# A change to a kernel

A Trainium2 kernel in raw Bass. Each change is traced through the code before it is run; then its result is given, and at the end why.

## The inputs

The reference program's inputs, by name, type and shape:

~~~text
L0_attn_hidden_states: float32 [16, 256, 128]
L0_attn_Wq: float32 [128, 128]
L0_attn_Wk: float32 [128, 128]
L0_attn_Wv: float32 [128, 128]
L0_attn_conv_q: float32 [128, 4]
L0_attn_conv_k: float32 [128, 4]
L0_attn_conv_v: float32 [128, 4]
L0_attn_Wb: float32 [4, 128]
L0_attn_Wmix: float32 [4, 128]
L0_attn_norm_w: float32 [32]
L0_attn_Wo: float32 [128, 128]
L0_ffn_Wq: float32 [128, 128]
L0_ffn_bq: float32 [128]
L0_ffn_Wk: float32 [128, 128]
L0_ffn_bk: float32 [128]
L0_ffn_Wv: float32 [128, 128]
L0_ffn_bv: float32 [128]
L0_ffn_Wo: float32 [128, 128]
L0_ffn_bo: float32 [128]
L0_ffn_gW: float32 [128, 8]
L0_ffn_gb: float32 [8]
L0_ffn_W1: float32 [8, 128, 256]
L0_ffn_b1: float32 [8, 256]
L0_ffn_W2: float32 [8, 256, 128]
L0_ffn_b2: float32 [8, 128]
L0_ffn_ln1_g: float32 [128]
L0_ffn_ln1_b: float32 [128]
L0_ffn_ln2_g: float32 [128]
L0_ffn_ln2_b: float32 [128]
L1_attn_w_in: float32 [128, 512]
L1_attn_conv_w: float32 [256, 1, 4]
L1_attn_conv_b: float32 [256]
L1_attn_w_B: float32 [256, 16]
L1_attn_w_C: float32 [16, 256]
L1_attn_w_out: float32 [256, 128]
L1_ffn_Wg: float32 [8, 128]
L1_ffn_W1: float32 [8, 256, 128]
L1_ffn_W2: float32 [8, 128, 256]
L1_ffn_W3: float32 [8, 256, 128]
L2_attn_w1: float32 [128, 128]
L2_attn_w2: float32 [128, 128]
L2_attn_v: float32 [128, 1]
L2_ffn_centroids: float32 [8, 128]
L2_ffn_ln_g: float32 [128]
L2_ffn_ln_b: float32 [128]
L2_ffn_w1: float32 [8, 128, 512]
L2_ffn_b1: float32 [8, 512]
L2_ffn_w2: float32 [8, 512, 128]
L2_ffn_b2: float32 [8, 128]
L3_attn_pos_embed: float32 [4, 256, 128]
L3_attn_W_Q: float32 [16, 128, 64]
L3_attn_b_Q: float32 [16, 64]
L3_attn_W_K: float32 [16, 128, 64]
L3_attn_b_K: float32 [16, 64]
L3_attn_W_V: float32 [16, 128, 64]
L3_attn_b_V: float32 [16, 64]
L3_attn_W_O: float32 [16, 64, 128]
L3_attn_b_O: float32 [128]
L3_ffn_gate_w: float32 [6, 128]
L3_ffn_gate_b: float32 [6]
L3_ffn_ew1: float32 [6, 128, 128]
L3_ffn_ew2: float32 [6, 128, 128]
L3_ffn_ew3: float32 [6, 128, 128]
L3_ffn_fc1: float32 [128, 128]
L3_ffn_fc2: float32 [128, 128]
L3_ffn_fc3: float32 [128, 128]
~~~

## The kernel

This version passes the check below. Parts that the changes do not touch are left out, as marked.

~~~python
from contextlib import ExitStack, contextmanager
import concourse.bass as bass
import numpy as np
from concourse import mybir
F32 = mybir.dt.float32
BF16 = mybir.dt.bfloat16
I32 = mybir.dt.int32
ALU = mybir.AluOpType
ACT = mybir.ActivationFunctionType
AX = mybir.AxisListType
P = 128
D = 128
BATCH = 16
SEQ = 256
TOK = BATCH * SEQ
BLK = TOK // P
GB = 4
GT = GB * P
GRP = TOK // GT
# ... lines 20 to 24 left out
        step = ctx.enter_context(nc.Fori(0, steps)) if steps > 1 else 0
# ... lines 26 to 35 left out
class Chain:
    def __init__(self, engine, sem):
        self.engine, self.sem, self.count = engine, sem, 0
    def __call__(self, instruction):
        self.count += 1
        instruction.then_inc(self.sem, 1)
        self.engine.wait_ge(self.sem, self.count)
class Memory:
    def __init__(self, nc, ctx):
        self.nc, self.ctx = nc, ctx
    def sb(self, name, shape, dt=F32):
        return self.ctx.enter_context(self.nc.sbuf_tensor(name, shape, dt))
    def psum(self, name, shape, dt=F32):
        return self.ctx.enter_context(self.nc.psum_tensor(name, shape, dt))
# ... lines 50 to 102 left out
WINDOW = 16
# ... lines 104 to 107 left out
        self.ident = mem.sb("ident", [P, P])
        self.ones = mem.sb("ones", [P, P])
        self.triu = mem.sb("triu", [P, P])
# ... lines 111 to 117 left out
        self.xnt = mem.sb("xn_ch", [P, TOK])
# ... lines 119 to 125 left out
        mem = Memory(nc, ctx)
        self.c, self.src, self.dst, self.dst_ch, self.gain, self.shift = c, src, dst, dst_ch, gain, shift
        self.combined, self.router, self.ready, self.banks = combined, router, ready, banks
        self.gate = mem.sb(name + "_gate", [P, 3, GB, D]) if combined else None
# ... lines 130 to 132 left out
        self.bias = mem.sb(name + "_bias", [P, GRP, GB])
# ... lines 134 to 180 left out
        y, spread = self.out(g), [P, GB, D]
# ... lines 182 to 263 left out
WAYS = 16
EXPONENT = 0x7F800000
GONE = 1e30
def experts(nc, c, st, name, src_ch, w_tok, n_exp, chunks, func, w1, w2, b1=None, w3=None, b2=None, residual=None, ready=(), spent=(),
            closing=None, late=(), out=None, fetch=(), fetched=None):
# ... lines 269 to 274 left out
        mem = Memory(nc, ctx)
# ... lines 276 to 281 left out
        py = [mem.psum(f"{name}_py{k}", [P, GB, D]) for k in range(2)]
# ... lines 283 to 470 left out
def top_two(nc, c, st, name, logits, gate_b, n_exp, w_tok, softmax, ready=()):
    with ExitStack() as ctx:
        mem = Memory(nc, ctx)
# ... lines 474 to 477 left out
        wide = [P, BLK, n_exp]
# ... lines 479 to 522 left out
CHUNK = 32
HEADS = 4
HD = 32
CPB = P // CHUNK
MATS = BLK * HEADS * CPB
NSEQ = GT // SEQ
# ... lines 529 to 544 left out
    TAPS = 4
# ... lines 546 to 552 left out
        mem = Memory(nc, ctx)
# ... lines 554 to 559 left out
        gate = mem.sb("gp_gate", [P, CH * SG, 2 * HEADS])
# ... lines 561 to 690 left out
def recur(nc, c, st, m, w_o, norm_w, inv, eps, fetch, fetched):
    with ExitStack() as ctx:
        mem = Memory(nc, ctx)
# ... lines 694 to 701 left out
        state = mem.sb("gr_state", [P, CPB, SG, P])
# ... lines 703 to 706 left out
        py = mem.psum("gr_py", [P, SG, P])
# ... lines 708 to 714 left out
        with phase(nc, names) as (block, _, sems):
# ... lines 716 to 838 left out
            def _(act):
# ... lines 840 to 854 left out
                def save_back(t):
                    act.wait_ge(back_ready, t + 1)
                    act.activation(by_seq[:, :, t, :], py[:, :, :].rearrange("p g (j i) -> p (g j) i", i=CHUNK), ACT.Copy,
                                   scale=norm_w[:, 0:1]).then_inc(back_saved, 1)
# ... lines 859 to 877 left out
            def _(dve):
                link = Chain(dve, dve_step)
                spread = [P, SG, P]
                by_head = lambda t: t.rearrange("p g (h x) -> p g h x", h=HEADS)
                wide = [P, SG, HEADS, HD]
# ... lines 883 to 904 left out
                def scale(t):
# ... lines 906 to 926 left out
            def _(pool):
                by_head = lambda t: t.rearrange("p g (h x) -> p g h x", h=HEADS)
                wide = [P, SG, HEADS, HD]
                def prepare(t):
# ... lines 931 to 938 left out
                    pool.tensor_tensor(by_head(v_rest[:, t % 3, :, :]), by_head(v_tok[:, t % 2, :, :]),
                                       m.v_keep[:, t, :, :].unsqueeze(3).to_broadcast(wide), ALU.mult).then_inc(in_ready, 1)
# ... lines 941 to 945 left out
        with phase(nc, names) as (block, _, (out_ready, out_saved_act, out_saved_dve)):
# ... lines 947 to 955 left out
            def _(act):
                for n in range(0, 8, 2):
                    act.wait_ge(out_ready, n + 1)
                    act.activation(st.s[:, 4 * n:4 * n + 4, :], banks[n][:, :, :], ACT.Copy).then_inc(out_saved_act, 1)
# ... lines 960 to 988 left out
def layers01(nc, c, st, a, landed):
    E, F = 8, 256
    U = E * F // P
    with ExitStack() as ctx:
        mem = Memory(nc, ctx)
# ... lines 994 to 1000 left out
        heads_fetched, ffn_fetched, x_fetched = (ctx.enter_context(nc.semaphore("l0_" + n))
                                                 for n in ("heads_fetched", "ffn_fetched", "x_fetched"))
        with ExitStack() as inner:
            mem = Memory(nc, inner)
            w3 = mem.sb("l0_w_qkv", [P, 3, P])
            taps = mem.sb("l0_taps", [P, 3, 4 * P])
# ... lines 1007 to 1026 left out
            ffn = [(gw[:, :], a["L0_ffn_gW"]), (gb[:, :], a["L0_ffn_gb"]), (norms[:, 0, :], a["L0_ffn_ln1_g"]),
# ... lines 1028 to 1030 left out
        INNER, STATES, TAPS = 256, 16, 4
        PARTS = INNER // P
        E1, H1 = 8, 256
        mem = Memory(nc, ctx)
        next_gw = mem.sb("l1f_gw", [P, E1])
# ... lines 1036 to 1048 stand in the diff
            mem = Memory(nc, inner)
            w_tok = mem.sb("l0f_w_tok", [P, BLK, E])
# ... lines 1051 to 1062 left out
        mem = Memory(nc, ctx)
# ... lines 1064 to 1066 left out
        ffn = [(w1[:, :, :], a["L1_ffn_W1"]), (w3[:, :, :], a["L1_ffn_W3"]), (w2[:, :, :], a["L1_ffn_W2"])]
        sent = nc.dram_tensor("l1x_sent", (TOK, D), F32, kind="Internal").ap()
# ... lines 1069 to 1075 stand in the diff
    HEADS, HD, ROW = 16, 8, 32
    QUADS = HEADS // 4
# ... lines 1078 to 1107 left out
    with ExitStack() as ctx:
        mem = Memory(nc, ctx)
# ... lines 1110 to 1125 left out
        with phase(nc, names, spent=[fetched]) as (block, _, sems):
# ... lines 1127 to 1142 left out
            def _(pool):
# ... lines 1144 to 1149 left out
                wide = [P, CPB, CHUNK, CHUNK]
# ... lines 1151 to 1249 left out
            def _(act):
                act.wait_ge(fetched, count)
                def save_q(n):
# ... lines 1253 to 1256 left out
                    act.activation(q[:, (n // QUADS) % 2, s, :], px[:, 0, :], ACT.Identity, bias=bq[:, s:s + 1]).then_inc(q_saved, 1)
                def exp(n):
# ... lines 1259 to 1262 left out
                    act.activation(prob[:, (n // 2) % 2, pair, :, :].rearrange("p g t s -> p g (t s)"),
                                   pst[:, :, :, :].rearrange("p g t s -> p g (t s)"), ACT.Exp, scale=SCALE).then_inc(exp_ready, 1)
                def save_z(n):
                    act.wait_ge(pz_ready, z_turn["pv", n] + 1)
                    act.activation(z[:, n % 2, :], pz[:, 0, :], ACT.Copy).then_inc(pz_free, 1)
# ... lines 1268 to 1271 left out
                def save_flip(b):
                    act.wait_ge(pz_ready, z_turn["flip", b] + 1)
                    act.activation(zt[:, :], pz[:, 0, :], ACT.Identity, bias=bv[:, 0:1]).then_inc(pz_free, 1)
# ... lines 1275 to 1289 left out
            def _(dve):
# ... lines 1291 to 1298 left out
                def highest(m):
# ... lines 1300 to 1304 left out
                    dve.tensor_reduce(to, ps[m % 2][:, :, :, :], AX.X, ALU.max, negate=True).then_inc(max_ready, 1)
# ... lines 1306 to 1338 left out
                        if what == "out":
                            add_out(n)
# ... lines 1341 to 1368 stand in the diff
        base = mem.sb("l1c_base", [P, E, T])
        thr = mem.sb("l1c_thr", [P, E, T])
        reached = mem.sb("l1c_reached", [P, E, T, BLK])
        part = mem.sb("l1c_part", [P, E, T])
        over = mem.sb("l1c_over", [P, E, T])
        kept = mem.sb("l1c_kept", [P, E])
# ... lines 1375 to 1393 stand in the diff
            def _(sp):
                for to, what in fetch:
                    sp.dma_start(to, what).then_inc(fetched, 16)
                sp.dma_start(sent.rearrange("(b p) d -> p b d", p=P), st.xn[:, :, :]).then_inc(kept_in_dram, 16)
                sp.dma_start(made.rearrange("(b p) d -> p b d", p=P), c.zero[:, 0:1, 0:D].to_broadcast([P, BLK, D])).then_inc(kept_in_dram, 16)
                sp.wait_ge(kept_in_dram, 32)
# ... lines 1400 to 1447 stand in the diff
                        for n in range(CH):
# ... lines 1449 to 1457 stand in the diff
                    pe.matmul(p_count[:, 0:E], c.ones[:, :], part[:, :, 0], start=True, stop=True)
                    pe.wait_ge(tie_ready, 1)
                    pe.matmul(p_before, c.ones[:, :], seen[:, :, :], start=True, stop=False)
                    pe.matmul(p_before, behind[:, :], tie[:, :, :], start=False, stop=True).then_inc(before_ready, 1)
                def first_places():
                    pe.wait_ge(lane_ready, 1)
                    pe.matmul(p_count[:, 0:E], c.triu[:, :], kept[:, :], start=True, stop=True).then_inc(first_ready, 1)
# ... lines 1465 to 1579 stand in the diff
                    if n + 1 < ROUNDS:
# ... lines 1581 to 1586 stand in the diff
                    if n + 1 < ROUNDS:
                        dve.scalar_tensor_tensor(thr[:, :, :], kept[:, :].unsqueeze(2).to_broadcast(rows), width[:, n:n + 1], base[:, :, :],
                                                 ALU.mult, ALU.add)
                    step(dve.scalar_tensor_tensor(low[:, :], kept[:, :], width[:, n:n + 1], low[:, :], ALU.mult, ALU.add))
                def find_ties():
                    step(dve.tensor_tensor(tie[:, :, :], score[:, :, :], low[:, :].unsqueeze(2).to_broadcast(spread), ALU.is_ge))
                    step(dve.tensor_scalar(low[:, :], low[:, :], width[:, ROUNDS - 1:ROUNDS], None, ALU.add))
# ... lines 1594 to 1600 stand in the diff
                    room = reached[:, :, 0, :]
                    dve.wait_ge(before_ready, 1)
                    step(dve.tensor_scalar(need[:, :], p_count[:, 0:E], -1.0, float(COUNT), ALU.mult, ALU.add))
                    step(dve.tensor_tensor(room, p_before, need[:, :].unsqueeze(2).to_broadcast(spread), ALU.is_lt))
                    step(dve.tensor_tensor(room, room, tie[:, :, :], ALU.mult))
                    step(dve.tensor_tensor(chosen[:, :, :], chosen[:, :, :], room, ALU.add))
# ... lines 1607 to 1618 stand in the diff
                    step(dve.tensor_scalar(seen[:, :, :], seen[:, :, :], -1.0, None, ALU.add))
                    step(dve.tensor_scalar(r.high[:, :, :], seen[:, :, :], float(P), None, ALU.is_ge))
                    for n in range(2, GB):
# ... lines 1622 to 1669 stand in the diff
        self.quarter = mem.sb("l1x_quarter", [P, GB])
# ... lines 1671 to 1673 left out
        self.piece = mem.sb("l1x_piece", [P, n_exp, BLK, 3], BF16)
def gathered_experts(nc, c, st, r, sent, made, E, chunks, w1, w3, w2, ready, landed, spent):
    V = 5
    with ExitStack() as ctx:
        mem = Memory(nc, ctx)
# ... lines 1679 to 1684 left out
        rows = mem.sb("l1x_rows", [P, E, GB, D])
# ... lines 1686 to 1693 left out
        py = mem.psum("l1x_py", [P, GB, D])
# ... lines 1695 to 1697 left out
        with phase(nc, gathers + names, spent=spent) as (block, _, sems):
# ... lines 1699 to 1728 left out
            def _(pe):
# ... lines 1730 to 1752 left out
                def down(e):
# ... lines 1754 to 1760 left out
                    ins.then_inc(y_ready, 1)
# ... lines 1762 to 1783 left out
            def _(dve):
                dve.wait_ge(*ready)
                link = Chain(dve, dve_step)
                def build(e):
                    if e >= 2:
                        dve.wait_ge(listed, e - 1)
                    wide = [P, BLK, GB]
# ... lines 1791 to 1810 left out
                def gate(u):
                    e, f = u // chunks, u % chunks
                    dve.wait_ge(act_ready, u + 1)
                    dve.wait_ge(h3_ready, u + 1)
                    if f == 0 and e >= 2:
                        dve.wait_ge(y_ready, e - 1)
                    dve.tensor_tensor(hidden[:, e % 2, f, :], ph3[u % 2][:, :], act_out[:, u % 2, :], ALU.mult).then_inc(hidden_ready, 1)
# ... lines 1818 to 1842 left out
def layer2_mix_and_choose(nc, c, st, band, w1, w2, v, ready, scores, chosen, slot, src_tok, sent, n_exp, count, spent):
# ... lines 1844 to 1849 left out
    PER = 8
    LEAD = 2
    TURNS = n_exp - 1
    ROUNDS = PER - 2
    T = WAYS - 1
    with ExitStack() as ctx:
        mem = Memory(nc, ctx)
        v_place = mem.sb("l2_v_place", [P, CHUNKS, WIDE])
        pick = mem.sb("l2_pick", [P, CHUNKS, KG])
        padded = mem.sb("l2_padded", [P, 2, WINDOW - 1 + SEQ])
        q = mem.sb("l2_q", [P, 2, SEQ])
        th = mem.sb("l2_tanh", [P, 2, WINDOW, SEQ])
        score = mem.sb("l2_score", [P, 2, SEQ])
# ... lines 1863 to 1871 left out
        biggest = mem.sb("l2c_biggest", [P, 1])
        bound = mem.sb("l2c_bound", [P, 1])
        index = mem.sb("l2c_index", [P, T])
        width = mem.sb("l2c_width", [P, ROUNDS])
        offsets = mem.sb("l2c_offsets", [P, ROUNDS, T])
        low = mem.sb("l2c_low", [P, 1])
        base = mem.sb("l2c_base", [P, T])
        thr = mem.sb("l2c_thr", [P, T])
        reached = mem.sb("l2c_reached", [P, T, BLK])
# ... lines 1881 to 1884 left out
        before = mem.sb("l2c_before", [P, BLK + 1])
        one = mem.sb("l2c_one", [P, n_exp * BLK])
        need = mem.sb("l2c_need", [P, 1])
# ... lines 1888 to 1891 left out
        p_count = mem.psum("l2c_count", [P, 4 * P])
# ... lines 1893 to 1925 left out
                def project(b):
                    if b >= 2:
                        pe.wait_ge(pq_saved, 2 * (b - 1))
                    x = st.xnt[:, b * SEQ:(b + 1) * SEQ]
                    pe.matmul(pp[b % 2][:, 0, :], w2[:, :], x, start=True, stop=True)
                    pe.matmul(pp[b % 2][:, 1, :], w1[:, :], x, start=True, stop=True).then_inc(proj_ready, 1)
# ... lines 1932 to 1963 left out
                def count_over(m, n):
                    e, s = divmod(CHUNKS * (m - LEAD) + n, PER)
                    if not 0 <= e < TURNS:
                        return
                    if s < ROUNDS:
                        pe.wait_ge(part_ready, (ROUNDS + 1) * e + s + 1)
                        pe.matmul(p_count[:, 0:T], c.ones[:, :], part[:, :], start=True, stop=True).then_inc(count_ready, 1)
                    elif s == ROUNDS:
                        pe.wait_ge(part_ready, (ROUNDS + 1) * (e + 1))
                        pe.matmul(p_count[:, 0:1], c.ones[:, :], part[:, 0:1], start=True, stop=True).then_inc(count_ready, 1)
                        pe.wait_ge(tie_ready, e + 1)
                        pe.matmul(p_before, c.ones[:, :], before[:, 0:BLK], start=True, stop=False)
                        pe.matmul(p_before, c.triu[:, :], tie[:, :], start=False, stop=True).then_inc(before_ready, 1)
# ... lines 1977 to 2021 left out
                def save_out(b):
                    act.wait_ge(out_ready, b + 1)
                    act.activation(st.s[:, 2 * b:2 * b + 2, :], po[:, :, :], ACT.Copy).then_inc(out_saved, 1)
# ... lines 2025 to 2078 left out
                def shift(g):
                    dve.wait_ge(score_turned, SET * (g + 1))
                    link(dve.tensor_reduce(small[:, :], pw[:, :, :], AX.X, ALU.max))
                    dve.tensor_tensor(prob[:, 2 * SET * g:2 * SET * (g + 1), :], pw[:, :, :],
                                      small[:, :].unsqueeze(2).to_broadcast([P, 2 * SET, WINDOW]), ALU.subtract).then_inc(shifted, 1)
                def share(g):
                    some = prob[:, 2 * SET * g:2 * SET * (g + 1), :]
                    dve.wait_ge(exp_ready, g + 1)
                    link(dve.tensor_reduce(small[:, :], some, AX.X, ALU.add))
                    link(dve.reciprocal(small[:, :], small[:, :]))
                    dve.tensor_tensor(some, some, small[:, :].unsqueeze(2).to_broadcast([P, 2 * SET, WINDOW]), ALU.mult)\
                       .then_inc(weight_ready, 1)
# ... lines 2091 to 2135 left out
                def count_back(e, s):
                    if s < ROUNDS:
                        dve.wait_ge(count_ready, (ROUNDS + 1) * e + s + 1)
                        step(dve.tensor_scalar(over[:, :], p_count[:, 0:T], count - 0.5, None, ALU.is_ge, ALU.add, accum_out=kept[:, :]))
                        if s + 1 < ROUNDS:
                            dve.scalar_tensor_tensor(thr[:, :], kept[:, 0:1].to_broadcast([P, T]), width[:, s:s + 1], base[:, :],
                                                     ALU.mult, ALU.add)
                        step(dve.scalar_tensor_tensor(low[:, :], kept[:, :], width[:, s:s + 1], low[:, :], ALU.mult, ALU.add))
# ... lines 2144 to 2186 left out
def layers23(nc, c, st, a, out, landed):
    E, F = 8, 512
# ... lines 2189 to 2191 left out
    with ExitStack() as ctx:
        mem = Memory(nc, ctx)
# ... lines 2194 to 2198 left out
        fetched, ffn_fetched = (ctx.enter_context(nc.semaphore("l2_" + n)) for n in ("fetched", "ffn_fetched"))
# ... lines 2200 to 2224 left out
        NEXT, HEADS, HD = 6, 16, 64
        PAIRS = HEADS // 2
        mem = Memory(nc, ctx)
# ... lines 2228 to 2231 left out
        next_fetched, next_ffn_fetched = (ctx.enter_context(nc.semaphore("l3_" + n)) for n in ("fetched", "ffn_fetched"))
# ... lines 2233 to 2253 left out
        mem = Memory(nc, ctx)
# ... lines 2255 to 2258 left out
def layer3_attention(nc, c, st, w, ready, fetch, fetched, spent):
    HEADS, HD = 16, 64
# ... lines 2261 to 2275 left out
        mem = Memory(nc, ctx)
# ... lines 2277 to 2418 left out
                def save_z(g):
                    b, n = g // PAIRS, g % PAIRS
                    act.wait_ge(z_ready, g + 1)
                    if b >= 2 and n == 0:
                        act.wait_ge(job_ready, turn_of["out", b - 2, 0] + 1)
                    act.activation(z[:, b % 2, n, :], pz[:, 0:SEQ], ACT.Identity, bias=bv[:, n:n + 1]).then_inc(z_saved, 1)
# ... lines 2425 to 2491 left out
        mem = Memory(nc, ctx)
        made = nc.dram_tensor("l2x_made", (TOK, D), F32, kind="Internal").ap()
        rows = mem.sb("l2x_rows", [P, BLK, D])
# ... lines 2495 to 2500 left out
        py = [inner.enter_context(nc.psum_tensor(f"l2x_py{n}", [P, GB, D], F32)) for n in range(2)]
# ... lines 2502 to 2630 left out
CH = SEQ // CHUNK
SG = BATCH // CPB
def gated_stack(nc, a, out):
    with ExitStack() as ctx:
        mem = Memory(nc, ctx)
        c, st = Constants(mem), State(mem)
# ... lines 2637 to 2642 left out
def rows(b, n=128):
# ... lines 2644 to 2722 left out
~~~

## The check

Each version is built for the chip and then run in the instruction-level simulator with its race detector on. The run must end, and the outputs must be finite and agree with the reference within bounds. A version can fail by a data race, a semaphore race, a deadlock, NaN or inf, wrong values, a read of memory that it has not written, or a refusal by the build. The simulator fills memory that was never written with NaN and refuses most reads of bytes that still belong to an earlier tile.

## Change 1, to the kernel above

~~~diff
--- before.py
+++ after.py
@@ -1036,13 +1036,16 @@
         score = mem.sb("l1f_score", [P, E1, BLK])
         next_fetched, next_ffn_fetched = (ctx.enter_context(nc.semaphore("l1_" + n)) for n in ("fetched", "ffn_fetched"))
         w_in = mem.sb("l1_w_in", [P, 2 * PARTS, P])
-        conv_w = mem.sb("l1_conv_w", [P, PARTS, TAPS])
+        taps = mem.sb("l1_taps", [P, P, PARTS, TAPS])
         conv_b = mem.sb("l1_conv_b", [P, PARTS])
-        w_b = mem.sb("l1_w_b", [P, PARTS, STATES])
-        w_c = mem.sb("l1_w_c", [STATES, PARTS, P])
+        w_b = mem.sb("l1_w_b", [P, PARTS, 2 * STATES])
+        w_c = mem.sb("l1_w_c", [3 * STATES, PARTS, P])
         w_out = mem.sb("l1_w_out", [P, PARTS, D])
-        next_fetch = [(next_gw[:, :], a["L1_ffn_Wg"]), (w_in[:, :, :], a["L1_attn_w_in"]), (conv_w[:, :, :], a["L1_attn_conv_w"]),
-                      (conv_b[:, :], a["L1_attn_conv_b"]), (w_b[:, :, :], a["L1_attn_w_B"]), (w_c[:, :, :], a["L1_attn_w_C"]),
+        next_fetch = [(next_gw[:, :], a["L1_ffn_Wg"]), (w_in[:, :, :], a["L1_attn_w_in"]),
+                      (taps[:, :, :, :].rearrange("p c n k -> p (c n k)"),
+                       a["L1_attn_conv_w"].rearrange("c n k -> (c n k)").unsqueeze(0).to_broadcast([P, INNER * TAPS])),
+                      (conv_b[:, :], a["L1_attn_conv_b"]), (w_b[:, :, 0:STATES], a["L1_attn_w_B"]),
+                      (w_c[0:STATES, :, :], a["L1_attn_w_C"]), (w_c[2 * STATES:, :, :], a["L1_attn_w_C"]),
                       (w_out[:, :, :], a["L1_attn_w_out"])]
         next_ready = (next_fetched, 16 * len(next_fetch))
         with ExitStack() as inner:
@@ -1069,7 +1072,7 @@
         made = nc.dram_tensor("l1x_made", (TOK, D), F32, kind="Internal").ap()
         r = Routes(mem, E1)
         chosen = mem.sb("l1f_chosen", [P, E1, BLK])
-        layer1_mix_and_choose(nc, c, st, (w_in, conv_w, conv_b, w_b, w_c, w_out), next_ready, ffn, next_ffn_fetched, [next_fetched],
+        layer1_mix_and_choose(nc, c, st, (w_in, taps, conv_b, w_b, w_c, w_out), next_ready, ffn, next_ffn_fetched, [next_fetched],
                               score, chosen, r, sent, made)
         gathered_experts(nc, c, st, r, sent, made, E1, H1 // P, w1, w3, w2, (next_ffn_fetched, 16 * len(ffn)), landed, [next_ffn_fetched])
 def attention16(nc, c, st, m, h, inv, eps, at, fetched, count):
@@ -1341,28 +1344,35 @@
 def layer1_mix_and_choose(nc, c, st, w, ready, fetch, fetched, spent, score, chosen, r, sent, made):
     INNER, STATES, TAPS = 256, 16, 4
     CH = INNER // P
-    PAD = TAPS - 1
     NSEQ = GT // SEQ
+    ROWS = 32
     E, T, ROUNDS = 8, 3, 12
     COUNT = TOK // E
     with ExitStack() as ctx:
         mem = Memory(nc, ctx)
-        w_in, conv_w, conv_b, w_b, w_c, w_out = w
-        padded = mem.sb("l1_padded", [P, 2, CH, NSEQ, PAD + SEQ])
-        conv = mem.sb("l1_conv", [P, 2, CH, NSEQ, SEQ])
-        zs = mem.sb("l1_zs", [P, 3, CH, GT])
-        decay = mem.sb("l1_decay", [STATES, SEQ])
-        drive = mem.sb("l1_drive", [STATES, 2, NSEQ, SEQ])
-        state = mem.sb("l1_state", [STATES, 2, NSEQ, SEQ])
+        w_in, taps, conv_b, w_b, w_c, w_out = w
+        w_x = mem.sb("l1_w_x", [P, CH, TAPS, P])
+        xc = mem.sb("l1_xc", [P, 2, CH, NSEQ, SEQ])
+        zs = mem.sb("l1_zs", [P, 2, CH, GT])
+        decay = mem.sb("l1_decay", [NSEQ * ROWS, SEQ])
+        drive = mem.sb("l1_drive", [NSEQ * ROWS, 2, SEQ])
+        state = mem.sb("l1_state", [NSEQ * ROWS, 2, SEQ])
         yz = mem.sb("l1_yz", [P, 2, CH, GT])
-        p_in = [mem.psum(f"l1_p_in{n}", [P, NSEQ, SEQ]) for n in range(2 * CH)]
-        p_b = mem.psum("l1_p_b", [STATES, NSEQ, SEQ])
-        p_y = mem.psum("l1_p_y", [P, GT])
+        p_x = [mem.psum(f"l1_p_x{n}", [P, NSEQ, SEQ]) for n in range(CH)]
+        p_z = mem.psum("l1_p_z", [P, GT])
+        p_b = mem.psum("l1_p_b", [NSEQ * ROWS, SEQ])
+        p_y = [mem.psum(f"l1_p_y{s}", [P, CH, SEQ]) for s in range(NSEQ)]
         p_count = mem.psum("l1c_count", [P, 4 * P])
         p_before = p_count[:, 2 * P:2 * P + E * BLK].rearrange("p (e b) -> p e b", e=E)
-        biggest = mem.sb("l1c_biggest", [P, 1])
-        bound = mem.sb("l1c_bound", [P, 1])
+        p_o = mem.psum("l1_p_o", [P, GB, D])
+        own = mem.sb("l1c_own", [P, E + 1])
+        top = mem.sb("l1c_top", [E + 1, 1])
+        diagonal = mem.sb("l1c_diagonal", [E + 1, E + 1])
+        tops = mem.sb("l1c_tops", [P, E + 1])
+        bound = tops[:, E:E + 1]
+        expo = mem.sb("l1s_expo", [P, E, BLK])
         index = mem.sb("l1c_index", [P, T])
+        unit = mem.sb("l1c_unit", [P, ROUNDS])
         width = mem.sb("l1c_width", [P, ROUNDS])
         offsets = mem.sb("l1c_offsets", [P, ROUNDS, T])
         low = mem.sb("l1c_low", [P, E])
@@ -1375,19 +1385,16 @@
         tie = mem.sb("l1c_tie", [P, E, BLK])
         seen = mem.sb("l1c_seen", [P, E, BLK])
         need = mem.sb("l1c_need", [P, E])
-        best = mem.sb("l1s_best", [P, E])
-        top = mem.sb("l1s_top", [P, E])
         fresh = mem.sb("l1s_fresh", [P, E, BLK])
         behind = mem.sb("l1s_behind", [P, P])
-        p_o = mem.psum("l1_p_o", [P, GB, D])
-        names = ["l1_" + n for n in ("set", "in_ready", "x_saved", "tap_ready", "z_saved", "dve_step", "conv_ready", "xc_ready",
+        names = ["l1_" + n for n in ("set", "taps_ready", "x_ready", "z_ready", "z_saved", "xc_ready",
                                      "b_ready", "drive_ready", "state_ready", "y_ready", "yz_ready", "o_ready", "o_saved", "row_set",
-                                     "biggest_ready", "bound_ready", "best_ready", "top_ready", "choose_step", "part_ready", "count_ready",
+                                     "own_ready", "own_turned", "diagonal_ready", "tops_ready", "choose_step", "part_ready", "count_ready",
                                      "tie_ready", "before_ready", "shifted", "exp_ready", "lane_ready", "first_ready", "share_ready",
                                      "sum_ready", "kept_in_dram")]
         with phase(nc, names, spent=spent) as (block, _, sems):
-            (set_, in_ready, x_saved, tap_ready, z_saved, dve_step, conv_ready, xc_ready, b_ready, drive_ready, state_ready,
-             y_ready, yz_ready, o_ready, o_saved, row_set, biggest_ready, bound_ready, best_ready, top_ready, choose_step, part_ready,
+            (set_, taps_ready, x_ready, z_ready, z_saved, xc_ready, b_ready, drive_ready, state_ready,
+             y_ready, yz_ready, o_ready, o_saved, row_set, own_ready, own_turned, diagonal_ready, tops_ready, choose_step, part_ready,
              count_ready, tie_ready, before_ready, shifted, exp_ready, lane_ready, first_ready, share_ready, sum_ready,
              kept_in_dram) = sems
             @block.sync
@@ -1400,48 +1407,61 @@
             @block.gpsimd
             def _(pool):
                 exact = dict(channel_multiplier=0, allow_small_or_imprecise_dtypes=True)
-                pool.memset(padded[:, :, :, :, :], 0.0).then_inc(set_, 1)
+                pool.wait_ge(*ready)
+                pool.memset(w_b[:, :, STATES:], 0.0).then_inc(taps_ready, 1)
+                for n in range(CH):
+                    pool.tensor_tensor(w_x[:, n, :, :], taps[:, :, n, :].rearrange("p c k -> p k c"), w_in[:, n, :].unsqueeze(1).to_broadcast([P, TAPS, P]), ALU.mult)\
+                        .then_inc(taps_ready, 1)
+                pool.iota(index[:, :], pattern=[[1, T]], base=1, **exact).then_inc(set_, 1)
+                for n in range(ROUNDS):
+                    pool.memset(unit[:, n:n + 1], 4.0 / (T + 1) ** (n + 1)).then_inc(set_, 1)
                 pool.memset(decay[:, :], 0.9).then_inc(set_, 1)
-                pool.iota(index[:, :], pattern=[[1, T]], base=1, **exact).then_inc(row_set, 1)
-                pool.wait_ge(biggest_ready, 1)
-                pool.partition_all_reduce(bound[:, :], biggest[:, :], P, bass.bass_isa.ReduceOp.max).then_inc(bound_ready, 1)
-                pool.wait_ge(best_ready, 1)
-                pool.partition_all_reduce(top[:, :], best[:, :], P, bass.bass_isa.ReduceOp.max).then_inc(top_ready, 1)
                 pool.memset(fresh[:, :, :], 1.0).then_inc(row_set, 1)
                 pool.iota(r.column[:, :], pattern=[[1, P]], base=0, **exact).then_inc(row_set, 1)
                 pool.iota(r.quarter[:, :], pattern=[[1, GB]], base=0, **exact).then_inc(row_set, 1)
                 pool.iota(r.number[:, :, 0], pattern=[[1, BLK]], base=0, **exact).then_inc(row_set, 1)
                 pool.iota(r.number[:, :, 1], pattern=[[0, BLK]], base=0, channel_multiplier=1, allow_small_or_imprecise_dtypes=True)\
                     .then_inc(row_set, 1)
-                pool.wait_ge(row_set, 6)
+                pool.wait_ge(row_set, 5)
                 pool.memset(fresh[:, :, 0:1], 0.0).then_inc(row_set, 1)
             @block.tensor
             def _(pe):
                 pe.wait_ge(*ready)
-                def project(g):
-                    for n in range(2 * CH):
-                        if g >= 1:
-                            if n < CH:
-                                pe.wait_ge(tap_ready, CH * (g - 1) + n + 1)
-                            else:
-                                pe.wait_ge(z_saved, CH * (g - 1) + n - CH + 1)
-                        pe.matmul(p_in[n][:, :, :], w_in[:, n, :], st.xnt[:, g * GT:(g + 1) * GT], start=True, stop=True)\
-                          .then_inc(in_ready, 1)
+                x_at = st.xnt[:, :].rearrange("p (s l) -> p s l", s=BATCH)
+                def convolve(g, n):
+                    if g == 0:
+                        pe.wait_ge(taps_ready, n + 2)
+                    else:
+                        pe.wait_ge(xc_ready, CH * (g - 1) + n + 1)
+                    for lag in range(TAPS):
+                        ins = pe.matmul(p_x[n][:, :, lag:], w_x[:, n, TAPS - 1 - lag, :],
+                                        x_at[:, g * NSEQ:(g + 1) * NSEQ, 0:SEQ - lag], start=(lag == 0), stop=(lag == TAPS - 1),
+                                        skip_group_check=True)
+                    ins.then_inc(x_ready, 1)
+                def project(g, n):
+                    if CH * g + n >= 1:
+                        pe.wait_ge(z_saved, CH * g + n)
+                    pe.matmul(p_z[:, :], w_in[:, CH + n, :], st.xnt[:, g * GT:(g + 1) * GT], start=True, stop=True).then_inc(z_ready, 1)
                 def drive_in(g):
                     if g >= 1:
                         pe.wait_ge(drive_ready, g)
                     for n in range(CH):
                         pe.wait_ge(xc_ready, CH * g + n + 1)
-                        ins = pe.matmul(p_b[:, :, :], w_b[:, n, :], conv[:, g % 2, n, :, :], start=(n == 0), stop=(n == CH - 1))
+                        for s in range(NSEQ):
+                            ins = pe.matmul(p_b[s * ROWS:(s + 1) * ROWS, :], w_b[:, n, :], xc[:, g % 2, n, s, :],
+                                            start=(n == 0), stop=(n == CH - 1), skip_group_check=True)
                     ins.then_inc(b_ready, 1)
-                def read_out(g, n):
-                    if n == 0:
-                        pe.wait_ge(state_ready, NSEQ * (g + 1))
-                    if CH * g + n >= 1:
-                        pe.wait_ge(yz_ready, CH * g + n)
-                    pe.matmul(p_y[:, :], w_c[:, n, :], state[:, g % 2, :, :], start=True, stop=True).then_inc(y_ready, 1)
+                def read_out(g):
+                    pe.wait_ge(state_ready, g + 1)
+                    if g >= 1:
+                        pe.wait_ge(yz_ready, NSEQ * g)
+                    for n in range(CH):
+                        for s in range(NSEQ):
+                            seq = slice(s * ROWS, s * ROWS + STATES)
+                            ins = pe.matmul(p_y[s][:, n, :], w_c[seq, n, :], state[seq, g % 2, :], start=True, stop=True)
+                    ins.then_inc(y_ready, 1)
                 def mix_out(g):
-                    pe.wait_ge(yz_ready, CH * (g + 1))
+                    pe.wait_ge(yz_ready, NSEQ * (g + 1))
                     if g >= 1:
                         pe.wait_ge(o_saved, g)
                     for j in range(GB):
@@ -1449,9 +1469,15 @@
                             ins = pe.matmul(p_o[:, j, :], yz[:, g % 2, n, j * P:(j + 1) * P], w_out[:, n, :],
                                             start=(n == 0), stop=(n == CH - 1))
                     ins.then_inc(o_ready, 1)
-                def count_over(r):
-                    if r < ROUNDS:
-                        pe.wait_ge(part_ready, r + 1)
+                def turn_own():
+                    pe.wait_ge(own_ready, 1)
+                    pe.transpose(p_count[0:E + 1, 0:P], own[:, :], c.ident[:, :]).then_inc(own_turned, 1)
+                def spread_tops():
+                    pe.wait_ge(diagonal_ready, 1)
+                    pe.matmul(p_count[:, P:P + E + 1], c.ones[0:E + 1, :], diagonal[:, :], start=True, stop=True).then_inc(tops_ready, 1)
+                def count_over(n):
+                    if n < ROUNDS:
+                        pe.wait_ge(part_ready, n + 1)
                         pe.matmul(p_count[:, 0:E * T], c.ones[:, :], part[:, :, :], start=True, stop=True).then_inc(count_ready, 1)
                 def settle_ties():
                     pe.wait_ge(part_ready, ROUNDS + 1)
@@ -1465,115 +1491,117 @@
                 def sums():
                     pe.wait_ge(share_ready, 1)
                     pe.matmul(p_count[:, 2 * E:3 * E], c.ones[:, :], need[:, :], start=True, stop=True).then_inc(sum_ready, 1)
-                for m in range(GRP + 3):
-                    count_over(2 * m)
+                project(0, 0)
+                turn_own()
+                spread_tops()
+                for m in range(GRP + 1):
                     if m < GRP:
-                        project(m)
-                    if 0 <= m - 2 < GRP:
-                        read_out(m - 2, 0)
-                    count_over(2 * m + 1)
-                    if 0 <= m - 1 < GRP:
-                        drive_in(m - 1)
+                        convolve(m, 0)
+                    if m >= 1:
+                        count_over(2 * m)
+                    if 1 <= m < GRP:
+                        project(m, 0)
+                    if m >= 1:
+                        read_out(m - 1)
+                    if m < GRP:
+                        convolve(m, 1)
+                    if m == GRP - 2:
+                        settle_ties()
                     if m == GRP - 1:
-                        settle_ties()
-                    if 0 <= m - 2 < GRP:
-                        read_out(m - 2, 1)
-                    if 0 <= m - 3 < GRP:
-                        mix_out(m - 3)
-                    if m == GRP:
                         first_places()
-                    if m == GRP + 2:
+                    if m == 0:
+                        count_over(0)
+                    if m < GRP:
+                        project(m, 1)
+                    if m >= 1:
+                        count_over(2 * m + 1)
+                    if m < GRP:
+                        drive_in(m)
+                    if m == 0:
+                        count_over(1)
+                    if m >= 1:
+                        mix_out(m - 1)
+                    if m == GRP - 1:
                         sums()
             @block.scalar
             def _(act):
                 act.wait_ge(*ready)
-                def save_x(g):
-                    for n in range(CH):
-                        act.wait_ge(in_ready, 2 * CH * g + n + 1)
-                        if g >= 2:
-                            act.wait_ge(conv_ready, CH * (g - 2) + n + 1)
-                            act.wait_ge(b_ready, g - 1)
-                        act.activation(padded[:, g % 2, n, :, PAD:], p_in[n][:, :, :], ACT.Copy).then_inc(x_saved, 1)
-                        act.activation(conv[:, g % 2, n, :, :], p_in[n][:, :, :], ACT.Copy, scale=conv_w[:, n, PAD:TAPS])\
-                           .then_inc(tap_ready, 1)
-                def save_z(g):
-                    for n in range(CH):
-                        act.wait_ge(in_ready, 2 * CH * g + CH + n + 1)
-                        if g >= 3:
-                            act.wait_ge(yz_ready, CH * (g - 3) + n + 1)
-                        act.activation(zs[:, g % 3, n, :].rearrange("p (a b) -> p a b", a=NSEQ), p_in[CH + n][:, :, :], ACT.Silu)\
-                           .then_inc(z_saved, 1)
-                def activate(g):
-                    for n in range(CH):
-                        act.wait_ge(conv_ready, CH * g + n + 1)
-                        act.activation(conv[:, g % 2, n, :, :], conv[:, g % 2, n, :, :], ACT.Silu, bias=conv_b[:, n:n + 1])\
-                           .then_inc(xc_ready, 1)
+                def save_z(g, n):
+                    act.wait_ge(z_ready, CH * g + n + 1)
+                    if g >= 2:
+                        act.wait_ge(yz_ready, NSEQ * (g - 1))
+                    act.activation(zs[:, g % 2, n, :], p_z[:, :], ACT.Silu).then_inc(z_saved, 1)
+                def activate(g, n):
+                    act.wait_ge(x_ready, CH * g + n + 1)
+                    if g >= 2:
+                        act.wait_ge(b_ready, g - 1)
+                    act.activation(xc[:, g % 2, n, :, :], p_x[n][:, :, :], ACT.Silu, bias=conv_b[:, n:n + 1]).then_inc(xc_ready, 1)
                 def save_drive(g):
                     act.wait_ge(b_ready, g + 1)
                     if g >= 2:
-                        act.wait_ge(state_ready, NSEQ * (g - 1))
-                    act.activation(drive[:, g % 2, :, :], p_b[:, :, :], ACT.Copy, scale=0.1).then_inc(drive_ready, 1)
+                        act.wait_ge(state_ready, g - 1)
+                    act.activation(drive[:, g % 2, :], p_b[:, :], ACT.Copy, scale=0.1).then_inc(drive_ready, 1)
                 def save_out(g):
                     act.wait_ge(o_ready, g + 1)
                     act.activation(st.s[:, g * GB:(g + 1) * GB, :], p_o[:, :, :], ACT.Copy).then_inc(o_saved, 1)
-                act.wait_ge(set_, 2)
-                for m in range(GRP + 3):
-                    if m < GRP:
-                        save_x(m)
-                        save_z(m)
+                act.wait_ge(shifted, 1)
+                act.activation(expo[:, :, :], expo[:, :, :], ACT.Exp).then_inc(exp_ready, 1)
+                for m in range(GRP + 2):
+                    if m == 0:
+                        save_z(0, 0)
                     if 0 <= m - 1 < GRP:
                         save_drive(m - 1)
+                    if 0 <= m - 2 < GRP:
+                        save_out(m - 2)
                     if m < GRP:
-                        activate(m)
-                    if 0 <= m - 3 < GRP:
-                        save_out(m - 3)
-                    if m == GRP + 1:
-                        act.wait_ge(shifted, 1)
-                        act.activation(score[:, :, :], score[:, :, :], ACT.Exp).then_inc(exp_ready, 1)
+                        activate(m, 0)
+                        if m >= 1:
+                            save_z(m, 0)
+                        activate(m, 1)
+                        save_z(m, 1)
             @block.vector
             def _(dve):
                 dve.wait_ge(*ready)
-                link = Chain(dve, dve_step)
-                def convolve(g, n):
-                    dve.wait_ge(x_saved, CH * g + n + 1)
-                    dve.wait_ge(tap_ready, CH * g + n + 1)
-                    out = conv[:, g % 2, n, :, :]
-                    for k in range(PAD):
-                        ins = dve.scalar_tensor_tensor(out, padded[:, g % 2, n, :, k:k + SEQ], conv_w[:, n, k:k + 1], out,
-                                                       ALU.mult, ALU.add)
-                        if k < PAD - 1:
-                            link(ins)
-                    ins.then_inc(conv_ready, 1)
+                step = Chain(dve, choose_step)
+                wide, spread, rows = [P, E, T, BLK], [P, E, BLK], [P, E, T]
                 def scan(g):
                     dve.wait_ge(drive_ready, g + 1)
                     if g >= 2:
-                        dve.wait_ge(y_ready, CH * (g - 1))
-                    for s in range(NSEQ):
-                        dve.tensor_tensor_scan(state[:, g % 2, s, :], decay[:, :], drive[:, g % 2, s, :], 0.0, ALU.mult, ALU.add)\
-                           .then_inc(state_ready, 1)
-                def gate(g, n):
-                    dve.wait_ge(y_ready, CH * g + n + 1)
-                    dve.wait_ge(z_saved, CH * g + n + 1)
+                        dve.wait_ge(y_ready, g - 1)
+                    dve.tensor_tensor_scan(state[:, g % 2, :], decay[:, :], drive[:, g % 2, :], 0.0, ALU.mult, ALU.add)\
+                       .then_inc(state_ready, 1)
+                def gate(g, s):
+                    dve.wait_ge(y_ready, g + 1)
+                    dve.wait_ge(z_saved, CH * (g + 1))
                     if g >= 2:
                         dve.wait_ge(o_ready, g - 1)
-                    dve.tensor_tensor(yz[:, g % 2, n, :], p_y[:, :], zs[:, g % 3, n, :], ALU.mult).then_inc(yz_ready, 1)
-                step = Chain(dve, choose_step)
-                wide, spread, rows = [P, E, T, BLK], [P, E, BLK], [P, E, T]
+                    seq = slice(s * SEQ, (s + 1) * SEQ)
+                    dve.tensor_tensor(yz[:, g % 2, :, seq], p_y[s][:, :, :], zs[:, g % 2, :, seq], ALU.mult).then_inc(yz_ready, 1)
+                def extremes():
+                    dve.tensor_reduce(own[:, 0:E], score[:, :, :], AX.X, ALU.max)
+                    step(dve.tensor_reduce(own[:, E:], score[:, :, :], AX.XY, ALU.max, apply_absolute_value=True))
+                    dve.tensor_scalar(own[:, E:], own[:, E:], 1e-30, None, ALU.max).then_inc(own_ready, 1)
+                    step(dve.tensor_scalar(behind[:, :], c.triu[:, :], -1.0, None, ALU.add))
+                    dve.wait_ge(set_, ROUNDS + 2)
+                    step(dve.tensor_tensor(offsets[:, :, :], unit[:, :].unsqueeze(2).to_broadcast([P, ROUNDS, T]),
+                                           index[:, :].unsqueeze(1).to_broadcast([P, ROUNDS, T]), ALU.mult))
+                    dve.wait_ge(own_turned, 1)
+                    step(dve.tensor_reduce(top[:, :], p_count[0:E + 1, 0:P], AX.X, ALU.max))
+                    dve.tensor_scalar(diagonal[:, :], c.ident[0:E + 1, 0:E + 1], top[:, :], None, ALU.mult).then_inc(diagonal_ready, 1)
                 def set_up():
-                    dve.wait_ge(bound_ready, 1)
-                    step(dve.tensor_scalar(bound[:, :].bitcast(I32), bound[:, :].bitcast(I32), EXPONENT, None, ALU.bitwise_and))
-                    step(dve.tensor_scalar(bound[:, :], bound[:, :], 2.0, None, ALU.mult))
-                    dve.wait_ge(row_set, 1)
-                    for n in range(ROUNDS):
-                        ins = dve.tensor_scalar(width[:, n:n + 1], bound[:, :], 2.0 / (T + 1) ** (n + 1), None, ALU.mult)
-                    step(ins)
-                    for n in range(ROUNDS):
-                        ins = dve.tensor_scalar(offsets[:, n, :], index[:, :], width[:, n:n + 1], None, ALU.mult)
-                    step(ins)
-                    step(dve.tensor_scalar(low[:, :], bound[:, 0:1].to_broadcast([P, E]), -1.0, None, ALU.mult))
+                    dve.wait_ge(tops_ready, 1)
+                    step(dve.tensor_copy(tops[:, :], p_count[:, P:P + E + 1]))
+                    dve.tensor_tensor(expo[:, :, :], score[:, :, :], tops[:, 0:E].unsqueeze(2).to_broadcast(spread), ALU.subtract)\
+                       .then_inc(shifted, 1)
+                    step(dve.tensor_scalar(bound.bitcast(I32), bound.bitcast(I32), EXPONENT, None, ALU.bitwise_and))
+                    dve.tensor_scalar(width[:, :], unit[:, :], bound, None, ALU.mult)
+                    dve.tensor_scalar(low[:, :], bound.to_broadcast([P, E]), -2.0, None, ALU.mult)
+                    step(dve.tensor_scalar(offsets[:, :, :], offsets[:, :, :], bound, None, ALU.mult))
                     step(dve.tensor_tensor(thr[:, :, :], low[:, :].unsqueeze(2).to_broadcast(rows),
                                            offsets[:, 0, :].unsqueeze(1).to_broadcast(rows), ALU.add))
                 def count_front(n):
+                    if n >= ROUNDS:
+                        return
                     step(dve.tensor_tensor(reached[:, :, :, :], score[:, :, :].unsqueeze(2).to_broadcast(wide),
                                            thr[:, :, :].unsqueeze(3).to_broadcast(wide), ALU.is_ge))
                     dve.tensor_reduce(part[:, :, :], reached[:, :, :, :], AX.X, ALU.add).then_inc(part_ready, 1)
@@ -1581,6 +1609,8 @@
                         dve.tensor_tensor(base[:, :, :], low[:, :].unsqueeze(2).to_broadcast(rows),
                                           offsets[:, n + 1, :].unsqueeze(1).to_broadcast(rows), ALU.add)
                 def count_back(n):
+                    if n >= ROUNDS:
+                        return
                     dve.wait_ge(count_ready, n + 1)
                     step(dve.tensor_scalar(over[:, :, :], p_count[:, 0:E * T].rearrange("p (e t) -> p e t", e=E), COUNT - 0.5, None, ALU.is_ge))
                     step(dve.tensor_reduce(kept[:, :], over[:, :, :], AX.X, ALU.add))
@@ -1594,7 +1624,7 @@
                     step(dve.tensor_tensor(chosen[:, :, :], score[:, :, :], low[:, :].unsqueeze(2).to_broadcast(spread), ALU.is_ge))
                     dve.tensor_reduce(part[:, :, 0], chosen[:, :, :], AX.X, ALU.add).then_inc(part_ready, 1)
                     step(dve.tensor_tensor(tie[:, :, :], tie[:, :, :], chosen[:, :, :], ALU.subtract))
-                    dve.wait_ge(row_set, 7)
+                    dve.wait_ge(row_set, 6)
                     dve.tensor_tensor_scan(seen[:, :, :].rearrange("p e b -> p (e b)"), fresh[:, :, :].rearrange("p e b -> p (e b)"),
                                            tie[:, :, :].rearrange("p e b -> p (e b)"), 0.0, ALU.mult, ALU.add).then_inc(tie_ready, 1)
                 def take_ties():
@@ -1607,12 +1637,11 @@
                     step(dve.tensor_tensor_scan(seen[:, :, :].rearrange("p e b -> p (e b)"), fresh[:, :, :].rearrange("p e b -> p (e b)"),
                                                 chosen[:, :, :].rearrange("p e b -> p (e b)"), 0.0, ALU.mult, ALU.add))
                     dve.tensor_copy(kept[:, :], seen[:, :, BLK - 1]).then_inc(lane_ready, 1)
-                def shift():
-                    dve.wait_ge(top_ready, 1)
-                    dve.tensor_tensor(score[:, :, :], score[:, :, :], top[:, :].unsqueeze(2).to_broadcast(spread), ALU.subtract)\
-                       .then_inc(shifted, 1)
+                def weigh_chosen():
+                    dve.wait_ge(exp_ready, 1)
+                    step(dve.tensor_tensor(expo[:, :, :], expo[:, :, :], chosen[:, :, :], ALU.mult))
+                    dve.tensor_reduce(need[:, :], expo[:, :, :], AX.X, ALU.add).then_inc(share_ready, 1)
                 def find_places():
-                    q = reached[:, :, 0, :]
                     dve.wait_ge(first_ready, 1)
                     step(dve.tensor_tensor(seen[:, :, :], seen[:, :, :], p_count[:, 0:E].unsqueeze(2).to_broadcast(spread), ALU.add))
                     step(dve.tensor_tensor(seen[:, :, :], seen[:, :, :], chosen[:, :, :], ALU.mult))
@@ -1622,48 +1651,33 @@
                         step(dve.scalar_tensor_tensor(r.high[:, :, :], seen[:, :, :], float(n * P), r.high[:, :, :], ALU.is_ge, ALU.add))
                     step(dve.scalar_tensor_tensor(r.lane[:, :, :], r.high[:, :, :], -float(P), seen[:, :, :], ALU.mult, ALU.add))
                 def share():
-                    dve.wait_ge(exp_ready, 1)
-                    step(dve.tensor_tensor(score[:, :, :], score[:, :, :], chosen[:, :, :], ALU.mult))
-                    dve.tensor_reduce(need[:, :], score[:, :, :], AX.X, ALU.add).then_inc(share_ready, 1)
                     dve.wait_ge(sum_ready, 1)
                     step(dve.reciprocal(need[:, :], p_count[:, 2 * E:3 * E]))
-                    step(dve.tensor_tensor(score[:, :, :], score[:, :, :], need[:, :].unsqueeze(2).to_broadcast(spread), ALU.mult))
+                    step(dve.tensor_tensor(expo[:, :, :], expo[:, :, :], need[:, :].unsqueeze(2).to_broadcast(spread), ALU.mult))
                     for n in range(3):
-                        step(dve.tensor_copy(r.piece[:, :, :, n], score[:, :, :]))
+                        step(dve.tensor_copy(r.piece[:, :, :, n], expo[:, :, :]))
                         if n < 2:
-                            step(dve.tensor_tensor(score[:, :, :], score[:, :, :], r.piece[:, :, :, n], ALU.subtract))
-                step(dve.tensor_reduce(biggest[:, :], score[:, :, :], AX.XY, ALU.max, apply_absolute_value=True))
-                dve.tensor_scalar(biggest[:, :], biggest[:, :], 1e-30, None, ALU.max).then_inc(biggest_ready, 1)
-                dve.tensor_reduce(best[:, :], score[:, :, :], AX.X, ALU.max).then_inc(best_ready, 1)
-                dve.tensor_scalar(behind[:, :], c.triu[:, :], -1.0, None, ALU.add)
-                dve.wait_ge(set_, 2)
+                            step(dve.tensor_tensor(expo[:, :, :], expo[:, :, :], r.piece[:, :, :, n], ALU.subtract))
+                extremes()
                 set_up()
-                for m in range(GRP + 3):
-                    if 2 * m < ROUNDS:
-                        count_front(2 * m)
-                    if 0 <= m - 2 < GRP:
-                        gate(m - 2, 0)
-                    if m < GRP:
-                        convolve(m, 0)
-                    if 2 * m < ROUNDS:
-                        count_back(2 * m)
-                        count_front(2 * m + 1)
-                    if m < GRP:
-                        convolve(m, 1)
+                for m in range(GRP + 1):
+                    if m >= 1:
+                        scan(m - 1)
+                    count_front(2 * m)
+                    if m == GRP - 2:
+                        find_ties()
+                    if m >= 1:
+                        gate(m - 1, 0)
+                        gate(m - 1, 1)
+                    count_back(2 * m)
+                    count_front(2 * m + 1)
+                    count_back(2 * m + 1)
+                    if m == GRP - 2:
+                        take_ties()
                     if m == GRP - 1:
-                        find_ties()
-                    if 0 <= m - 2 < GRP:
-                        gate(m - 2, 1)
-                    if 0 <= m - 1 < GRP:
-                        scan(m - 1)
-                    if 2 * m < ROUNDS:
-                        count_back(2 * m + 1)
-                    if m == GRP - 1:
-                        take_ties()
-                        shift()
-                    if m == GRP:
                         find_places()
-                share()
+                        weigh_chosen()
+                        share()
 class Routes:
     def __init__(self, mem, n_exp):
         self.column = mem.sb("l1x_column", [P, P])
~~~

### Trace

1. Hunks in order.
- Fetch list: `conv_w` becomes `taps` [P, P, 2, 4], 4 KiB per partition. `w_b` widens to 32 columns and `w_c` to 48 partitions, and the list grows by one DMA.
- Call: passes `taps`.
- Allocations: `w_x`, `xc`, two-slot `zs`, 64-partition `decay`/`drive`/`state`. PSUM becomes p_x×2, p_z, p_b, p_y×2, p_count, p_o. `own`, `top`, `diagonal`, `tops`, `expo` and `unit` are added.
- Semaphore names: changed.
- Pool: both partition reductions go; w_x products and unit memsets come.
- TensorE: convolution by lagged matmuls, transpose and spread of the maxima, new order.
- ScalarE, VectorE: new waits, an early Exp, a loop of 9 trips on VectorE and 10 on ScalarE.

2. Constants. GT = 512, GRP = 8, NSEQ = 2, CH = 2, ROUNDS = 12. The fetch list has 8 entries and `16 * len(next_fetch)` follows it. The `names` list and the unpacking of `sems` agree one by one, from `set` through `tops_ready` to `kept_in_dram`.

3. Is every byte read also written? `w_c` is filled on partitions 0–15 and 32–47, and `seq` reads exactly 0:16 and 32:48. `w_b` columns 0–15 come by DMA, and 16–31 by `pool.memset(w_b[:, :, STATES:], 0.0)`. TensorE reads them in `drive_in`, after `pe.wait_ge(taps_ready, n + 2)`: value 2 stands for the memset plus the first product, in Pool issue order. Thus p_b rows 16–31 and 48–63 are zero. `taps` is filled by a 1024-element broadcast, 128·2·4. The host layout of `L1_attn_conv_w` is left out, so whether its dims merge cannot be checked beyond the old [P, 2, 4] shape.

4. Convolution arithmetic. The old form was out[t] = Σ w[k]·x[t+k−3]. The new form, with lag = 3−k, adds x[t−lag]·w_x[3−lag]. For lag 3 the output is `p_x[n][:, :, 3:]`, [P, 2, 253], and the input is 0:253, so shapes agree and no sequence leaks into the next. Lag 0 with start writes all 512 columns, so later lags accumulate over set bits. The product `taps[:, :, n, :]` as (k c) times `w_in[:, n, :]` gives the right weight for output channel c.

5. Drive groups. Could the start flag of s=1 clear the group of s=0? The outputs are partitions 0–31 and 32–63 of one bank. The Trainium skill's PSUM page states that the cleared region is the bank times the quadrants written, so the two groups remain independent.

6. Read-out. The two row tiles start at partitions 0 and 32. The skill's PSUM page warns that different row tiles may not write one bank together. Here s picks `p_y[s]`, and each is 2·256·4 = 2 KiB, one bank. With p_b taking a whole bank the set is 2+1+1+2+1+1 = 8 banks. p_b itself is only 1 KiB; were placement packed without rounding, p_y would start mid-bank and the separation would fail. The allocator's rounding is not shown. `po[:, :, :]`, saved into a [P, 2, 128] slice, appears to be another 1 KiB PSUM tensor in passing code. This remains a residual risk, not a finding.

7. Set-up. `own` [128, 9] is transposed to p_count[0:9, 0:128] after `own_ready`. VectorE reduces it to `top`, then `diagonal` is ident times top. `ones[0:9]` with `diagonal` puts top[j] on every partition. Each p_count write is preceded by VectorE's signal: `diagonal_ready` follows the stepped reduce, and the first `part_ready` follows the stepped copy into `tops`. `set_` counts 1 + 12 + 1 = 14 = ROUNDS + 2. `row_set` reaches 5 and then 6, matching both waits.

8. Widths. Formerly the doubled bound times 2/4^(n+1); now the masked bound times 4/4^(n+1), equal. `low` is −2·bound, also equal. `low` is unstepped, but the later `step` on `offsets` stands after it on the same engine before `thr` reads it; the same shape as the old width loop followed by one step.

9. Start-up deadlock? ScalarE first waits for `shifted`. That needs TensorE's transpose and spread, which stand after `project(0, 0)`; it has no wait on ScalarE. Pool waits only for `ready`. No cycle. m=0: convolve(0,0), convolve(0,1), count_over(0), project(0,1) with z_saved ≥ 1, drive_in(0), count_over(1). VectorE needs count_ready 1 then 2; both arrive, because ScalarE runs save_z(0,0), activate(0,0), activate(0,1) without other inputs.

10. m=1. VectorE: scan(0) at drive_ready 1, count_front(2), gate(0,·). TensorE: convolve(1,0) at xc_ready 1, count_over(2) at part_ready 3, project(1,0) at z_saved 2, read_out(0) at state_ready 1. ScalarE: save_drive(0), activate(1,0), save_z(1,0), so project(1,1) gets z_saved 3. drive_in(1) has drive_ready 1 and mix_out(0) has yz_ready 2.

11. Slot reuse at g=2 and beyond. xc waits b_ready g−1, zs waits yz_ready 2(g−1), drive waits state_ready g−1, state waits y_ready g−1, yz waits o_ready g−1; each names group g−2. Single PSUM slots: p_b waits drive_ready g, p_y waits yz_ready 2g, p_o waits o_saved g, p_z waits z_saved CH·g+n, p_x waits xc_ready. All hold.

12. End. Rounds 0–11 finish at m=5. At m=6 VectorE runs find_ties, then gate(5,·), whose read_out precedes settle_ties on TensorE; then take_ties. At m=7 first_places follows convolve(7,1), and sums follows mix_out(6), whose gate(6,·) VectorE has passed before find_places. At m=8 read_out(7) and mix_out(7) run; ScalarE saves group 7 at m=9. No wait is short.

13. Softmax. `expo` replaces the in-place score. ScalarE's Exp follows `shifted` and VectorE's use follows `exp_ready`. `need` is rewritten after take_ties has used it, and inverted only after `sum_ready`. p_count[:, 16:24] is written after find_places has read columns 0–7.

14. Space. Layer 1 gains w_x 4 KiB and expo 1 KiB, and loses padded (about 8 KiB), zs 4 KiB, drive and state 4 KiB. `taps` adds 4 KiB from layer 0 on; that total cannot be formed from the printed lines.

15. Forecast: a pass. The riskiest access is the paired row-tile write into `p_y[s]`, closed by the index s choosing separate 2 KiB tensors, with p_b's 1 KiB placement as the remaining doubt. Next are the extra 4 KiB in layer 0 and the merge of the conv weight dims.

Verdict before the run: it passes the check (chance of passing: 74 in 100).

### Result

The version passed the check. It also gave the right result on a Trainium2 chip.

## Why change 1 passed

A near version failed with a data race:

~~~text
PsumBankConflict: PSUM bank conflict (core 0): PE WRITE(l1c_count) and the earlier DVE READ(l1c_count) both use PSUM bank 6, partitions 0-31, and nothing orders them: the earlier instruction is DVE instruction #1310 and engine PE is only synchronized with DVE instructions through #1309.
Prior Instruction I-11928 : DVE TensorTensor wait:S[l1_first_ready]>=1 out=[dt.float32@l1c_seen_set:[[256, 128], [1, 256]]] in=[dt.float32@l1c_seen_set:[[256, 128], [1, 256]], dt.float32@l1c_count_set:[[512, 128], [1, 8], [0, 32]]] op=AluOpType.add  update:S[l1_choose_step]++1
[cut]
~~~

From that version to this one:

~~~diff
--- before.py
+++ after.py
@@ -1676,6 +1676,6 @@
                         take_ties()
                     if m == GRP - 1:
+                        find_places()
                         weigh_chosen()
-                        find_places()
                         share()
 class Routes:
~~~

The easiest place to break is the trip m = GRP - 1 = 7, the last but one, where two exchanges share `p_count`. `find_places` reads columns 0–7, while `sums` writes columns 16–23 of the same bank with only `pe.wait_ge(share_ready, 1)` before it. Disjoint columns do not help: the Trainium skill's PSUM page gives the rule, that two engines may not access one bank and quadrant at once, and the message reports a breach of it.

In this version VectorE calls `find_places()` before `weigh_chosen()`. The read of `p_count[:, 0:E]` is wrapped in `step`, so VectorE waits for it before it reaches `.then_inc(share_ready, 1)`. Hence `share_ready` covers that read.

The near version called `weigh_chosen()` first. `share_ready` could then rise, and TensorE could write, while the add was still to come. The message names that add as the prior access: a TensorTensor waiting on `l1_first_ready`, with a count operand of 8 columns broadcast by 32. TensorE was synchronized only through #1309, likely the reduce that raises `share_ready`; the add is #1310. The printed message cuts off the TensorE instruction, but `sums` holds the only write to `p_count` that TensorE issues after `first_places`.

The kernel before the change had the same order: `find_places()` inside the loop, and `share()`, which then raised `share_ready`, after it.

The trace in hindsight. The forecast was right. Step 13 decided it, with "written after find_places has read columns 0–7"; it states the order without the `share_ready` wait that enforces it.

No step's conclusion is false. Step 9's "Pool waits only for `ready`" passes over `pool.wait_ge(row_set, 5)`, but Pool raises that semaphore itself, so no cycle follows.

Step 6 left bank rounding open and step 14 the space total; the space total rested on left-out lines, as did the weight layout in step 3. The build and the right values settle space and layout for this version. The message puts `l1c_count` columns 0–7 in bank 6; if the printed tensors start at bank 0, that fits only a rounded `p_b`, since packing would begin `p_count` in bank 5. The right result on the chip agrees.

To carry over. When several exchanges share one PSUM bank and phases on the reading engine are reordered, check that every earlier read of the bank has completed before the semaphore that releases the next TensorE write, even where the columns are disjoint.
